# A change to a kernel

A Trainium2 kernel in raw Bass. Each change is traced through the code before it is run; then its result is given, and at the end why.

## The inputs

From the reference program:

~~~python
kernel_name = 'mk_perceiver_d2_seqx_r4_8c0ce6'
~~~

The reference program's inputs, by name, type and shape:

~~~text
x: float32 [2, 256, 256]
ctx_1024: float32 [2, 4096, 256]
mask_1x1xSxS2_ik1: int32 [1, 1, 256, 4096]
L0_xattn_wq: float32 [256, 256]
L0_xattn_wk: float32 [256, 256]
L0_xattn_wv: float32 [256, 256]
L0_xattn_wo: float32 [256, 256]
L0_xattn_rel_bias: float32 [32, 16]
L0_attn_W_in: float32 [256, 1024]
L0_attn_conv_w: float32 [512, 1, 4]
L0_attn_conv_b: float32 [512]
L0_attn_W_x: float32 [512, 33]
L0_attn_A_log: float32 [512, 16]
L0_attn_D_param: float32 [512]
L0_attn_W_out: float32 [512, 256]
L0_ffn_W_r: float32 [256, 256]
L0_ffn_W_k: float32 [256, 256]
L0_ffn_W_v: float32 [256, 256]
L0_ffn_mu_r: float32 [256]
L0_ffn_mu_k: float32 [256]
L1_xattn_Wq: float32 [256, 256]
L1_xattn_bq: float32 [256]
L1_xattn_Wk: float32 [256, 256]
L1_xattn_bk: float32 [256]
L1_xattn_Wv: float32 [256, 256]
L1_xattn_bv: float32 [256]
L1_xattn_Wo: float32 [256, 256]
L1_xattn_bo: float32 [256]
L1_attn_time_decay: float32 [256]
L1_attn_time_first: float32 [256]
L1_attn_key_w: float32 [256, 256]
L1_attn_value_w: float32 [256, 256]
L1_attn_recep_w: float32 [256, 256]
L1_attn_out_w: float32 [256, 256]
L1_ffn_w_gate: float32 [1024, 256]
L1_ffn_w_up: float32 [1024, 256]
L1_ffn_w_down: float32 [256, 1024]
~~~

## The kernel

This version passes the check below. Parts that the changes do not touch are left out, as marked.

~~~python
from contextlib import ExitStack
import numpy as np
import concourse.bass as bass
from concourse import mybir
F32 = mybir.dt.float32
BF16 = mybir.dt.bfloat16
I32 = mybir.dt.int32
ALU = mybir.AluOpType
ACT = mybir.ActivationFunctionType
AX = mybir.AxisListType
B, T, D = 2, 256, 256
S = 4096
H, DH = 16, 16
R = B * T
RT = R // 128
KC = D // 128
CH = 512
NCH = B * S // CH
HG = 4
NG = H // HG
NT = S // 128
QT = NT // 4
VW = DH + 1
ROWS = 6 * DH
KROWS = ROWS + 3
DI = 512
DC = DI // 128
# ... lines 28 to 38 left out
UNITS = 2 * HG * (S // CH)
STEPS = 2 * NG
# ... lines 41 to 45 left out
def units_at(k, j, part):
    first = sum(map(sum, UNITS_AT[OWN if j >= OWN else 0:j])) + sum(UNITS_AT[j][:part])
    first, k = (first, k + 2) if j >= OWN else (first + LEAD, k + 1)
    return [(k, first + m) for m in range(UNITS_AT[j][part] if k < STEPS else 0)]
# ... lines 50 to 53 left out
def unit(u):
    q, r = divmod(u, UNITS // 4)
    hh, r = divmod(r, 4)
    tt, c2 = divmod(r, 2)
    return q, hh, tt, 2 * q + c2
def build(nc, A, out):
    ctx = ExitStack()
    with ctx:
# ... lines 62 to 64 left out
        def sem(name):
            if name not in sems:
                sems[name] = ctx.enter_context(nc.semaphore(name))
            return sems[name]
        k_dram = [nc.dram_tensor(f"k_parts{L}", (H, 3 * DH, B * S), BF16, kind="Internal").ap() for L in range(2)]
        v_dram = [nc.dram_tensor(f"v_ones{L}", (NG, 128, B * NT * HG * VW), F32, kind="Internal").ap() for L in range(2)]
        q_dram = [nc.dram_tensor(f"q_parts{L}", (3, H * DH, R), BF16, kind="Internal").ap() for L in range(2)]
        bias_dram = nc.dram_tensor("bias_vectors", (H, 128 + 2 * VEC), F32, kind="Internal").ap()
        x = sb("x", [128, RT, D], F32)
        xn = sb("xn", [128, RT, D], F32)
        xnT = sb("xnT", [128, KC, R], F32)
        wo_pad = sb("wo_pad", [128, NG, D], F32)
        identf = sb("identf", [128, 128], F32)
        identb = sb("identb", [128, 128], BF16)
        zsel = sb("zsel", [128, HG], F32)
# ... lines 80 to 94 left out
        acoef = sb("acoef", [128, DC * NS], F32)
        Kz = [sb(f"Kz{b}", [128, HG, S], BF16) for b in range(B)]
        Tz = sb("Tz", [128, H * 3 * CH], BF16)
        Vz = sb("Vz", [128, B, NT * HG * VW], F32)
        Qz = sb("Qz", [128, H * R], BF16)
        Pz = sb("Pz", [128, 8960], F32)
        OT = sb("OT", [128, NG, R], F32)
        PS = ctx.enter_context(nc.psum_tensor("PS", [128, 8, 512], F32))
        K0, K1 = (Kz[b][:, :, :].rearrange("p h s -> p (h s)").bitcast(F32) for b in range(B))
        Vf = Vz[:, :, :].rearrange("p a b -> p (a b)")
        Qf = Qz[:, :].bitcast(F32)
# ... lines 106 to 111 left out
        def kb(s, half, part):
            o = 2048 + 1536 * s + 256 * (3 * half + part)
# ... lines 114 to 116 left out
        def vb(s):
            return Pz[:, 6144 + 1088 * s:6144 + 1088 * s + 1088].rearrange("p (g w) -> p g w", g=NG)
# ... lines 119 to 124 left out
        wx = tile3(K0, 3584, DC, 2 * NS + 1)
        wout = tile3(K0, 3716, DC, D)
        wr = tile3(Pz, 0, KC, D)
        wkey = tile3(Pz, 512, KC, D)
        wval = tile3(Pz, 1024, KC, D)
        relb = Vf[0:NB, 1600:1600 + H]
        onehot = Vf[0:NB, 1664:1664 + 2 * VEC]
        bvec = OTf[0:H, 128:128 + 2 * VEC]
        bpad = Vf[0:H, 2944:2944 + 128 + 2 * VEC]
        bias_rows = Tz[:, 0:2 * HG * RW].bitcast(F32).rearrange("p (h n) -> p h n", n=RW)
        bias_cols = Tz[:, 2 * HG * RW:2 * HG * (RW + TW)].bitcast(F32).rearrange("p (h n) -> p h n", n=TW)
        bjunk = Tz[:, 2 * HG * (RW + TW):2 * HG * (RW + TW) + 3 * CH].rearrange("p (a n) -> p a n", a=3)
        qf = [tile3(K1, 0, 2, R), tile3(Pz, 2048, 2, R)]
        qr = [tile3(K1, 1024, 2, R), tile3(Pz, 3072, 2, R)]
        qpart = [[tile3(z, o + 512 * a, 2, R // 2).bitcast(BF16) for a in range(3)] for z, o in ((K1, 2048), (Qf, 0))]
# ... lines 140 to 148 left out
        xin = K1[:, 0:DC * B * XW].rearrange("p (m b t) -> p m b t", m=DC, b=B)
        xc = tile3(K1, 2072, DC, R)
        uu = tile3(K1, 4120, DC, R)
        dt = K1[:, 6168:6680]
        abar = [PS[:, 2 + m_ % 2, :] for m_ in range(DC)]
        dbx = [tile3(Vf, 2048, DC, R), tile3(K1, 2072, DC, R)]
        res = tile3(Qf, 0, DC, R)
# ... lines 156 to 158 left out
        hc = tile3(OTf, 0, DC, R)
        bcp = Tz[0:96, 24064:24576]
        bt32 = Pz[0:32, 8320:8576].bitcast(BF16)
        yg = tile3(K1, 0, DC, R)
# ... lines 163 to 165 left out
        xr = tile3(Vf, 0, KC, R)
        xk = tile3(Vf, 1024, KC, R)
        rg = tile3(Vf, 2048, RT, D)
        ka = tile3(Qf, 0, KC, R)
        kq = tile3(Qf, 1024, KC, R)
# ... lines 171 to 192 left out
        def kv_store(e, L, i, s):
            c = 2 * i + s
            for half in range(2):
                e.wait_ge(sem(f"kv_lo{half}"), c + NCH * L + 2)
                for part in range(3):
                    dst = k_dram[L].rearrange("h (a d) s -> h a d s", a=3)[8 * half:8 * half + 8, part, :, bass.ds(c * CH, CH)]
                    e.dma_start(dst, kb(s, half, part)).then_inc(sem(f"kv_kstored{s}"), 16)
            e.wait_ge(sem("kv_vcopied"), 4 * (c + NCH * L) + 6)
            w = 4 * HG * VW
            e.dma_start(v_dram[L].rearrange("g p w -> p g w")[:, :, bass.ds(c * w, w)], vb(s))\
                .then_inc(sem(f"kv_vstored{s}"), 16)
        def kv_pe(e, L, i, s, between=None):
# ... lines 205 to 223 left out
        def kv_value_tile(s, half, st):
            t = 2 * half + st
            to = vb(s).rearrange("p g (t h w) -> p g t h w", t=4, w=VW)[:, :, t, :, 0:DH]
            return to, PS[:, 6, st * D:st * D + D].rearrange("p (g h d) -> p g h d", g=NG, d=DH)
# ... lines 228 to 234 left out
        def kv_act_values(e, L, i, s, half):
# ... lines 236 to 239 left out
            for st in range(2):
                to, of = kv_value_tile(s, half, st)
                e.activation(to, of, ACT.Identity).then_inc(sem("kv_vcopied"), 1)
# ... lines 243 to 252 left out
        def kv_dve(e, L, i, s, between=None):
            c = 2 * i + s + NCH * L
            for half in range(2):
# ... lines 256 to 268 left out
                if half == 1 and L == 0:
                    e.wait_ge(sem(f"kv_vstored{s}"), 16 * (i + NCH // 2 * L + 1))
                    e.wait_ge(sem("kv_vps"), 2 * c + 2)
                    for st in range(2):
                        to, of = kv_value_tile(s, half, st)
                        e.tensor_copy(to, of).then_inc(sem("kv_vcopied"), 1)
# ... lines 275 to 282 left out
        def kv_begin(e, L):
            for s in range(2):
                v = vb(s).rearrange("p g (t w) -> p g t w", w=VW)
                for g in range(NG):
                    e.memset(v[:, g, :, DH:VW], 1.0).then_inc(sem("kv_ones"), 1)
            e.wait_ge(sem("kv_ones"), 2 * NG * (L + 1))
# ... lines 289 to 296 left out
        def ln_dve(e, k, transposed=True):
# ... lines 298 to 303 left out
            e.tensor_scalar(vare[:, :], mv[:, :, 1], EPS, None, ALU.add).then_inc(sem("ln_var"), 1)
            e.wait_ge(sem("ln_rstd"), k + 1)
# ... lines 306 to 311 left out
        def ln_pool(e, k):
            e.wait_ge(sem("ln_var"), k + 1)
            e.tensor_tensor(rstd[:, :], vare[:, :], nhalf[:, :], ALU.pow).then_inc(sem("ln_rstd"), 1)
# ... lines 315 to 330 left out
                m.then_inc(sem("q_ps"), 1)
        def q_dve(e, L):
            for half in range(2):
                e.wait_ge(sem("q_ps"), 2 * L + half + 1)
                if L == 0:
                    mark(e.tensor_copy(qf[L][:, half, :], PS[:, 2 + half, :]))
                else:
                    mark(e.tensor_scalar(qf[L][:, half, :], PS[:, 2 + half, :], col(CBQ + half), float(DH) ** -0.5,
                                         ALU.add, ALU.mult))
            settle(e)
            e.tensor_copy(qpart[L][0], qf[L]).then_inc(sem("q_part"), 1)
            e.wait_ge(sem("q_part"), 3 * L + 1)
            link(e, e.tensor_tensor(qr[L], qf[L], qpart[L][0], ALU.subtract))
            e.tensor_copy(qpart[L][1], qr[L]).then_inc(sem("q_part"), 1)
            e.wait_ge(sem("q_part"), 3 * L + 2)
            e.tensor_tensor(qpart[L][2], qr[L], qpart[L][1], ALU.subtract).then_inc(sem("q_part"), 1)
        def q_store(e, L):
            for part in range(3):
# ... lines 349 to 359 stand in the diff
        def at_step(L, g, b, scale, more=0):
            return at_group(g, 2 * scale, (2 * NG * L + b) * scale + more)
        def at_load_keys(e, L, g, b, q):
            w = S // 4
            for rows in (3 * DH, 2 * DH, DH):
                r0 = {3: 0, 2: 3, 1: 5}[rows // DH] * DH
                src = k_dram[L][bass.ds(at_group(g, HG), HG), 0:rows, b * S + q * w:b * S + q * w + w]
                e.dma_start(Kz[b][r0:r0 + rows, :, q * w:q * w + w], src.rearrange("h r s -> r h s"))\
                    .then_inc(sem(f"at_k{b}{q}"), 16)
        def at_load_values(e, L, g, b, q):
            w = QT * HG * VW
            o = b * NT * HG * VW + q * w
            src = v_dram[L][bass.ds(at_group(g, 1), 1), :, o:o + w].rearrange("g p w -> (g p) w")
            e.dma_start(Vz[:, b, q * w:q * w + w], src).then_inc(sem(f"at_v{b}{q}"), 16)
        def at_load(e, L, g, b):
            for q in range(4):
                e.wait_ge(sem("at_pv"), at_step(L, g, b, NT, QT * (q + 1) + 4 - 2 * NT))
                at_load_keys(e, L, g, b, q)
                at_load_values(e, L, g, b, q)
        def unit_bank(k, u):
            return UBANK[bank_turn(UNITS * k + u) % 3]
        def rows_bank(k):
            return UBANK[(rows_before(k) + k) % 3]
        def at_count(L, k, scale, more=0):
            return (STEPS * L + k) * scale + more
        def at_pe_unit(e, L, k, u, bank=None):
            g, b = divmod(k, 2)
# ... lines 387 to 392 stand in the diff
                e.wait_ge(sem("at_qrows"), at_count(L, k - 1, 2, 2))
            else:
                e.wait_ge(sem("at_seen"), at_count(L, k, UNITS, u + 1 + (since < 2)))
            o = (HG * g + hh) * R + b * T + tt * 128
            e.matmul(PS[:, unit_bank(k, u) if bank is None else bank, :], Qz[0:ROWS, o:o + 128],
                     Kz[b][0:ROWS, hh, c * CH:c * CH + CH], start=True, stop=True).then_inc(sem("at_unit"), 1)
        def at_pe_rows(e, L, k):
            e.wait_ge(sem("at_mparts"), at_count(L, k, 1, 1))
            e.wait_ge(sem("at_seen"), at_count(L, 0, UNITS, rows_before(k) + 1))
            for hh in range(HG):
                p0 = 96 - 32 * (hh // 2)
                for tt in range(2):
                    o = (hh % 2) * T + tt * 128
                    m = e.matmul(PS[p0:p0 + 3, rows_bank(k), o:o + 128], mparts[:, :, 2 * hh + tt], identb[:, :],
                                 start=True, stop=True)
            m.then_inc(sem("at_rows"), 1)
        def at_pe_scores(e, L, k, i):
            g, b = divmod(k, 2)
# ... lines 411 to 413 left out
            for hh in range(HG):
                bank = 2 * (i % 2) + hh // 2
                o = (hh % 2) * T
                if L == 1 and (hh == 0 or hh == 2 and i < 2):
                    e.matmul(PS[:, bank, :].rearrange("p (h t) -> p h t", h=2), identb[:, :],
                             maskTs[:, i:i + 1, :].broadcast_to([128, 2, T]), start=True, stop=False,
                             skip_group_check=True)
                elif L == 1 and hh == 2:
                    e.wait_ge(sem("at_masked"), at_count(0, k, NT - 2, i - 1))
                q = (HG * g + hh) * R + b * T
                m = e.matmul(PS[:, bank, o:o + T], Kz[b][0:KROWS, hh, i * 128:i * 128 + 128], Qz[0:KROWS, q:q + T],
                             start=(L == 0), stop=True, skip_group_check=True)
            m.then_inc(sem("at_scores"), 1)
        def at_pe_values(e, L, k, i):
# ... lines 428 to 430 left out
            if i % QT == 0:
                e.wait_ge(sem(f"at_v{b}{i // QT}"), 16 * (NG * L + g + 1))
            e.wait_ge(sem("at_exp"), at_count(L, k, NT, i + 3))
            for hh in range(HG):
                o = (i * HG + hh) * VW
                m = e.matmul(PS[32 * hh:32 * hh + VW, 6, 0:T], Vz[:, b, o:o + VW],
                             probs(i)[:, hh * T:hh * T + T], start=(i == 0), stop=(i == NT - 1),
                             skip_group_check=True)
            m.then_inc(sem("at_pv"), 1)
        def at_pe_units(e, L, k, j, part):
            for kk, u in units_at(k, j, part):
                at_pe_unit(e, L, kk, u)
        def at_pe_step(e, L, k):
            for j in range(NT // 2):
                if j == ROWS_AT and k + 1 < STEPS:
                    at_pe_rows(e, L, k + 1)
                for part in range(2):
                    at_pe_units(e, L, k, j, part)
                    if j < NT // 2 - 1:
                        at_pe_scores(e, L, k, 2 * j + 2 + part)
                    elif k + 1 < STEPS:
                        at_pe_scores(e, L, k + 1, part)
                at_pe_units(e, L, k, j, 2)
                for part in range(2):
                    at_pe_values(e, L, k, 2 * j + part)
        def at_dve_unit(e, L, k, u, bank=None):
            g, b = divmod(k, 2)
            q, hh, tt, c = unit(u)
# ... lines 459 to 462 left out
            to = mx[:, 2 * hh + tt, c:c + 1]
            if L == 0 and c == 0:
                o = RW - CH - 128 * (1 - tt)
                e.sem_inc(sem("at_turn"), 1)
                e.tensor_tensor_reduce(bjunk[:, u % 3, :], ps, bias_rows[:, hh, o:o + CH][:, ::-1], 1.0, LOWEST,
                                       ALU.add, ALU.max, to).then_inc(sem("at_seen"), 1)
            elif L == 0:
                e.tensor_reduce(to, ps, AX.X, ALU.max).then_inc(sem("at_seen"), 1)
            else:
                e.sem_inc(sem("at_turn"), 1)
                e.tensor_tensor_reduce(junk[:, u % 3, :], ps, masks[:, tt, c * CH:c * CH + CH], 1.0, LOWEST,
                                       ALU.add, ALU.max, to).then_inc(sem("at_seen"), 1)
# ... lines 475 to 484 left out
        def at_dve_units(e, L, k, j, part):
            for kk, u in units_at(k, j, part):
                at_dve_unit(e, L, kk, u)
        def at_dve_step(e, L, k):
            for j in range(NT // 2):
                if j == OWN and k + 1 < STEPS:
                    at_dve_top(e, L, k + 1)
                for part in range(2):
                    at_dve_units(e, L, k, j, part)
                    if L == 0 and j == 0 and part == 0:
                        at_dve_bias(e, k, 2)
                    if L == 0 and j == NT // 2 - 1 and k + 1 < STEPS:
                        at_dve_bias(e, k + 1, part)
# ... lines 498 to 510 left out
        def at_act_rows(e, L, k):
            g, b = divmod(k, 2)
            e.wait_ge(sem("at_rows"), at_count(L, k, 1, 1))
            for m_ in range(2):
                p0 = 96 - 32 * m_
                o = (HG * g + 2 * m_) * R
                to = Qz[96:99, o:o + 2 * R].rearrange("p (h r) -> p h r", h=2)
                e.activation(to[:, :, b * T:b * T + T], PS[p0:p0 + 3, rows_bank(k), :].rearrange("p (h t) -> p h t", h=2),
# ... lines 519 to 555 left out
            e.sem_inc(sem("at_ocopied"), 2)
        def bias_table(g, more, width):
            of = bias_dram[bass.ds(at_group(g, HG), HG)]
            return bass.AP(of.tensor, of.offset + more, [[1, 128], [128 + 2 * VEC, HG], [1, width]])
        def bias_load_rows(e, g, first=False):
            if not first:
                e.wait_ge(sem("at_seen"), at_step(0, (g[0], g[1] - 1), 1, UNITS, UNITS // 4 + 3))
            e.dma_start(bias_rows, bias_table(g, 0, RW)).then_inc(sem("bias_rows"), 16)
        def bias_load_cols(e, g, first=False):
            if not first:
                e.wait_ge(sem("at_biased"), at_step(0, (g[0], g[1] - 1), 1, 6, 6))
            e.dma_start(bias_cols, bias_table(g, 128 + VEC + 1, TW)).then_inc(sem("bias_cols"), 16)
        def at_load_all(e, L):
            with e.Fori(1, NG) as g:
                if L == 0:
                    bias_load_rows(e, (g, 0))
                at_load(e, L, (g, 0), 0)
                if L == 0:
# ... lines 574 to 580 stand in the diff
            for u in range(DONE):
                at_pe_unit(e, L, 1, u)
            at_pe_rows(e, L, 0)
            e.wait_ge(sem("at_ones"), B * HG * (L + 1))
            for u in range(DONE, DONE + 2):
                at_pe_unit(e, L, 1, u)
            for i in range(2):
                at_pe_scores(e, L, 0, i)
            for u in range(DONE + 2, LEAD):
                at_pe_unit(e, L, 1, u)
            for k in range(STEPS):
                at_pe_step(e, L, k)
        def at_dve(e, L):
            if L == 1:
                for u in range(UNITS):
                    at_dve_unit(e, L, 0, u)
            at_dve_top(e, L, 0)
            for u in range(DONE + 2):
                at_dve_unit(e, L, 1, u)
            if L == 0:
                for i in range(2):
                    at_dve_bias(e, 0, i)
            for u in range(DONE + 2, LEAD):
                at_dve_unit(e, L, 1, u)
            for k in range(STEPS):
                at_dve_step(e, L, k)
        EARLY = (0, 1, 2)
        def early_units(do, e, i, s, cuts):
            def between(place):
                for k in range(*cuts[place:place + 2]):
                    u = UNITS // 4 * (i - 4) + 8 * s + k
                    do(e, 0, 0, u, EARLY[u % 3])
            return between
# ... lines 614 to 626 stand in the diff
            at_act_out(e, L, STEPS - 1)
        zwide = Qf[:, 0:64 * 32]
        def fin_pe(e, L):
            e.wait_ge(sem("at_ocopied"), 2 * NG * (L + 1) + 2)
            e.wait_ge(sem("ld_small"), 16 * 7)
            for g in range(NG):
                for r in range(RT):
                    o = (g * RT + r) * HG
                    m = e.matmul(PS[:, 0, o:o + HG], OT[:, g, r * 128:r * 128 + 128], zsel[:, :], start=True, stop=True)
            m.then_inc(sem("fin_z"), 1)
            e.wait_ge(sem("fin_zwide"), L + 1)
            for g in range(NG):
                for r in range(RT):
                    o = (g * RT + r) * 128
                    m = e.matmul(PS[:, 1 + g, r * 128:r * 128 + 128], zwide[:, o:o + 128], identf[:, :], start=True, stop=True)
                m.then_inc(sem("fin_zb"), 1)
            e.wait_ge(sem("fin_o"), NG * (L + 1))
            e.wait_ge(sem(f"ld_wo{L}"), 64)
            for r in range(RT):
                for g in range(NG):
                    m = e.matmul(PS[:, 5 + 2 * (r // 2), (r % 2) * D:(r % 2) * D + D], OT[:, g, r * 128:r * 128 + 128],
                                 wo_pad[:, g, :], start=(g == 0), stop=(g == NG - 1))
                m.then_inc(sem("fin_proj"), 1)
        def fin_dve(e, L):
            e.wait_ge(sem("fin_z"), L + 1)
            link(e, e.reciprocal(zr[:, :], PS[:, 0, 0:64]))
            e.tensor_copy(zwide.rearrange("p (a m) -> p a m", m=32), zr[:, :].unsqueeze(2).broadcast_to([128, 64, 32]))\
                .then_inc(sem("fin_zwide"), 1)
            for g in range(NG):
                e.wait_ge(sem("fin_zb"), NG * L + g + 1)
                i_ = e.tensor_tensor(OT[:, g, :], OT[:, g, :], PS[:, 1 + g, :], ALU.mult)
                if L == 0:
                    i_.then_inc(sem("fin_o"), 1)
                else:
                    link(e, i_)
                    e.tensor_scalar(OT[:, g, :], OT[:, g, :], col(CBV + g), None, ALU.add).then_inc(sem("fin_o"), 1)
            for rr in range(RT // 2):
                e.wait_ge(sem("fin_proj"), RT * L + 2 * rr + 2)
                xx = x[:, 2 * rr:2 * rr + 2, :]
# ... lines 666 to 677 stand in the diff
                xx = x[:, 2 * rr:2 * rr + 2, :]
                mark(e.tensor_tensor(xx, xx, PS[:, 2 + rr, :].rearrange("p (r d) -> p r d", r=2), ALU.add))
            settle(e)
        def ssm_slots(e, slot):
            with e.Fori(0, NS // 2 - 1) as i:
                slot(i, 0)
                slot(i, 1)
            slot(NS // 2 - 1, 0)
            slot(NS // 2 - 1, 1, more=False)
        def ssm_pe(e):
            e.wait_ge(sem("ln_T"), 4)
            e.wait_ge(sem("ld_mid"), 16 * 5)
            for m_ in range(2 * DC):
                if m_ >= 4:
                    e.wait_ge(sem("ssm_xr"), m_ - 3)
                for k in range(KC):
                    m = e.matmul(PS[:, (2 + m_) % 4, :], win[:, k, m_ * 128:m_ * 128 + 128], xnT[:, k, :],
                                 start=(k == 0), stop=(k == KC - 1))
                m.then_inc(sem("ssm_in"), 1)
            e.wait_ge(sem("ssm_xr"), 2 * DC)
            e.wait_ge(sem("ssm_xc"), DC)
            for k in range(DC):
                m = e.matmul(PS[:, 2, :], wx[:, k, 0:1].broadcast_to([128, 128]), xc[:, k, :],
                             start=(k == 0), stop=(k == DC - 1))
            m.then_inc(sem("ssm_zps"), 1)
            for k in range(DC):
                m = e.matmul(PS[0:2 * NS, 3, :], wx[:, k, 1:1 + 2 * NS], xc[:, k, :],
                             start=(k == 0), stop=(k == DC - 1))
# ... lines 706 to 709 left out
            for m_ in range(2):
                e.wait_ge(sem("ssm_xcd"), m_ + 1)
                e.matmul(PS[:, m_, :], identf[:, :], xcd[:, m_, :], start=True, stop=False,
                         skip_group_check=True).then_inc(sem(f"ssm_hfree{m_}"), 1)
# ... lines 714 to 717 left out
                         start=True, stop=True).then_inc(sem("ssm_b"), 1)
            def spread_c(n, more):
                e.wait_ge(sem("ssm_hc"), 4 * n + 8)
                if more:
                    e.wait_ge(sem("ssm_bcopied"), n + 3)
                e.matmul(PS[:, 7, :], bcsel[0:96, bass.ds(n + NS, 1)].broadcast_to([96, 128]), bcp,
                         start=True, stop=True).then_inc(sem("ssm_c"), 1)
            def y_sum(n):
                for m_ in range(2):
                    e.wait_ge(sem("ssm_hc"), 4 * n + m_ + 9)
                    e.matmul(PS[:, m_, :], identf[:, :], hc[:, m_, :], start=False, stop=True,
                             skip_group_check=True).then_inc(sem(f"ssm_hfree{m_}"), 1)
            def slot(i, s, more=True):
                n = 2 * i + s
                if more:
                    spread_b(n + 1)
                kv_pe(e, 1, i, s, lambda place: spread_c(n, more) if place == 1 else None)
# ... lines 735 to 742 stand in the diff
                bank = (2 + m_) % 4
                if m_ < DC:
                    e.activation(xin[:, m_, :, 3:XW], PS[:, bank, :].rearrange("p (b t) -> p b t", b=B),
                                 ACT.Identity).then_inc(sem("ssm_xr"), 1)
                else:
                    e.activation(res[:, m_ - DC, :], PS[:, bank, :], ACT.Silu).then_inc(sem("ssm_xr"), 1)
            for m_ in range(DC):
                e.wait_ge(sem("ssm_conv"), 3 * DC + m_ + 1)
                e.activation(xc[:, m_, :], xc[:, m_, :], ACT.Silu).then_inc(sem("ssm_xc"), 1)
            e.wait_ge(sem("ssm_zps"), 1)
            e.activation(tmp, PS[:, 2, :], ACT.Abs).then_inc(sem("ssm_abs"), 1)
            e.wait_ge(sem("ssm_abs"), 1)
            e.activation(tmp2, tmp, ACT.Exp, scale=-1.0).then_inc(sem("ssm_abs"), 1)
            e.wait_ge(sem("ssm_abs"), 2)
            e.activation(tmp, tmp2, ACT.Ln, bias=1.0).then_inc(sem("ssm_ln"), 1)
            e.wait_ge(sem("ssm_dt"), 1)
            e.wait_ge(sem("c_dve"), 2)
# ... lines 760 to 764 left out
            def decays(n, ms):
                for m_ in ms:
                    e.wait_ge(sem("ssm_scan"), 4 * n + m_ + 1)
                    e.activation(v3(abar[m_])[:, :, 1:T], v3(dt)[:, :, 1:T], ACT.Exp,
                                 scale=acoef[:, bass.ds(n * DC + m_, 1)]).then_inc(sem("ssm_abar"), 1)
# ... lines 770 to 785 left out
        def ssm_pool(e):
# ... lines 787 to 792 left out
            e.wait_ge(sem("ssm_uu"), DC)
            def inputs(n, s):
                for m_ in range(DC):
# ... lines 796 to 808 left out
        def ssm_dve(e):
            e.wait_ge(sem("ssm_pad"), 1)
            for j in range(4):
                for m_ in range(DC):
                    src = xin[:, m_, :, j:j + T]
                    to = xc[:, m_, :].rearrange("p (b t) -> p b t", b=B)
                    if j == 0:
                        e.wait_ge(sem("ssm_xr"), m_ + 1)
                        e.tensor_scalar(to, src, col(CW + 4 * m_), col(CB + m_), ALU.mult, ALU.add)\
                            .then_inc(sem("ssm_conv"), 1)
                    else:
                        e.wait_ge(sem("ssm_conv"), DC * (j - 1) + m_ + 1)
                        e.scalar_tensor_tensor(out=to, in0=src, scalar=col(CW + 4 * m_ + j), in1=to,
                                               op0=ALU.mult, op1=ALU.add).then_inc(sem("ssm_conv"), 1)
            for m_ in range(DC):
                to, done = (xcd[:, m_, :], "ssm_xcd") if m_ < 2 else (ysum[m_], f"ssm_hfree{m_}")
                e.wait_ge(sem("ssm_xc"), m_ + 1)
                e.tensor_scalar(to, xc[:, m_, :], col(CD + m_), None, ALU.mult).then_inc(sem(done), 1)
# ... lines 827 to 839 left out
            e.memset(PS[:, 2:4, :].rearrange("p a (b t) -> p a b t", b=B)[:, :, :, 0:1], 0.0).then_inc(sem("ssm_azero"), 1)
            for m_ in range(DC):
                e.wait_ge(sem("ssm_xc"), m_ + 1)
                e.tensor_tensor(uu[:, m_, :], xc[:, m_, :], dt, ALU.mult).then_inc(sem("ssm_uu"), 1)
            def scans(n, s):
                for m_ in range(DC):
# ... lines 846 to 849 left out
            def outputs(n, s):
                for m_ in range(DC):
# ... lines 852 to 863 left out
            for m_ in range(DC):
                e.wait_ge(sem(f"ssm_hfree{m_}"), NS + 1)
                e.tensor_tensor(yg[:, m_, :], ysum[m_], res[:, m_, :], ALU.mult).then_inc(sem("ssm_yg"), 1)
            proj_dve(e, "ssm")
# ... lines 868 to 870 left out
        def mask_load_ahead(e, i, s):
            e.wait_ge(sem("mask_done"), 2 * i + s + 1)
            mask_load(e, i + 1, s)
        def mask_dve(e, i, s):
            e.wait_ge(sem(f"mask_ld{s}"), 16 * (i + 1))
            e.tensor_scalar(maskall[:, bass.ds((2 * i + s) * 1024, 1024)], maski[s], 0.0, MASKED,
                            ALU.is_equal, ALU.mult).then_inc(sem("mask_done"), 1)
        def mix_dve(e):
# ... lines 879 to 883 left out
            for c in range(KC):
                for j, (to, mu) in enumerate(((xr, CNR), (xk, CNK))):
                    tb = to[:, c, :].rearrange("p (b t) -> p b t", b=B)
                    xb = xnT[:, c, :].rearrange("p (b t) -> p b t", b=B)
                    e.scalar_tensor_tensor(out=tb[:, :, 1:T], in0=xb[:, :, 0:T - 1], scalar=col(mu + c), in1=tb[:, :, 1:T],
                                           op0=ALU.mult, op1=ALU.add).then_inc(sem("mix_x"), 1)
            for m_ in range(2):
                e.wait_ge(sem("mix_relu"), m_ + 1)
                e.tensor_tensor(ka[:, m_, :], kq[:, m_, :], kq[:, m_, :], ALU.mult).then_inc(sem("mix_ka"), 1)
            for rr in range(RT // 2):
                e.wait_ge(sem("rows_proj"), PROJ["mix"] + 2 * rr + 2)
                e.wait_ge(sem("mix_r"), rr + 1)
                mark(e.tensor_tensor(gated[:, 2 * rr:2 * rr + 2, :], rg[:, 2 * rr:2 * rr + 2, :],
                                     PS[:, 2 + rr, :].rearrange("p (r d) -> p r d", r=2), ALU.mult))
            settle(e)
            link(e, e.tensor_tensor(x[:, :, :], x[:, :, :], gated, ALU.add))
        def mix_pe(e):
            e.wait_ge(sem("ld_mix"), 16 * 4)
            e.wait_ge(sem("mix_x"), 2 * KC)
            for m_ in range(2):
                for c in range(KC):
                    m = e.matmul(PS[:, m_, :], wkey[:, c, m_ * 128:m_ * 128 + 128], xk[:, c, :],
                                 start=(c == 0), stop=(c == KC - 1))
                m.then_inc(sem("mix_k"), 1)
            e.wait_ge(sem("kv_res1"), 2 * NCH + 1)
            e.wait_ge(sem("ssm_hc"), 4 * NS + 8)
            for r in range(RT):
                for c in range(KC):
# ... lines 912 to 919 stand in the diff
                e.activation(kq[:, m_, :], PS[:, m_, :], ACT.Relu).then_inc(sem("mix_relu"), 1)
            for rr in range(RT // 2):
                e.wait_ge(sem("mix_rps"), 2 * rr + 2)
                e.activation(rg[:, 2 * rr:2 * rr + 2, :], PS[:, (5, 7)[rr], :].rearrange("p (r d) -> p r d", r=2),
                             ACT.Sigmoid).then_inc(sem("mix_r"), 1)
        wval1 = tile3(K0, 0, KC, D)
        wrec1 = tile3(K0, 512, KC, D)
        wout1 = tile3(K0, 1024, KC, D)
        AW = T + 1
        e1, e2, e1b, e2b, rden = (tile3(K0, 1536 + 512 * j, KC, T) for j in range(5))
        pp = K0[:, 4096:4096 + KC * AW].rearrange("p (c t) -> p c t", c=KC)
        bb = K0[:, 4612:4612 + KC * AW].rearrange("p (c t) -> p c t", c=KC)
        ww = tile3(K0, 5128, KC, T)
        pmx = tile3(K0, 5640, KC, T)
        zeros = K0[:, 6152:6152 + T]
        dpb = tile3(K0, 6408, KC, T)
        den = tile3(K0, 6920, KC, T)
        aa = K1[:, 0:KC * B * AW].rearrange("p (c b t) -> p c b t", c=KC, b=B)
        rs = tile3(K1, 1032, KC, R)
        d1 = tile3(K1, 2056, KC, R)
        t1 = tile3(K1, 3080, KC, R)
        t2 = tile3(K1, 4104, KC, R)
        def fb(t):
            return t.unsqueeze(1).broadcast_to([128, B, T])
        def v3(t):
            return t.rearrange("p (b t) -> p b t", b=B)
        def tm_dve_decay(e):
            def step(i_):
                link(e, i_)
            e.wait_ge(sem("at_pv"), NT * (4 * NG - 1) + 4)
# ... lines 950 to 963 left out
            for c in range(KC):
                step(e.tensor_tensor_scan(bb[:, c, 1:AW], e1b[:, c, :], e2b[:, c, :], 0.0, ALU.mult, ALU.add))
                step(e.tensor_tensor(den[:, c, :], e1[:, c, :], bb[:, c, 0:T], ALU.mult))
                step(e.tensor_tensor(den[:, c, :], den[:, c, :], e2[:, c, :], ALU.add))
                step(e.tensor_scalar(den[:, c, :], den[:, c, :], 1e-6, None, ALU.add))
                step(e.reciprocal(rden[:, c, :], den[:, c, :]))
        def tm_act_decay(e):
            e.wait_ge(sem("tm_exponents"), 1)
            for t in (e1, e2, e1b, e2b):
                f = t.rearrange("p c t -> p (c t)")
                e.activation(f, f, ACT.Exp).then_inc(sem("tm_factors"), 1)
        def tm_pe(e):
            e.wait_ge(sem("ln_T"), 10)
            e.wait_ge(sem("ld_tm"), 48)
            for w, bank, name in ((wval1, 2, "tm_v"), (wrec1, 4, "tm_r")):
                for m_ in range(2):
                    for c in range(KC):
# ... lines 981 to 988 stand in the diff
                e.activation(rs[:, m_, :], PS[:, 4 + m_, :], ACT.Sigmoid).then_inc(sem("tm_rs"), 1)
        def tm_dve(e):
            link(e, e.memset(aa[:, :, :, 0:1], 0.0))
            for c in range(KC):
                e.wait_ge(sem("tm_v"), c + 1)
                ps = v3(PS[:, 2 + c, :])
                mark(e.tensor_tensor(v3(d1[:, c, :]), ps, fb(e2b[:, c, :]), ALU.mult))
                mark(e.tensor_tensor(v3(t2[:, c, :]), ps, fb(e2[:, c, :]), ALU.mult))
            settle(e)
            for c in range(KC):
                for b in range(B):
                    mark(e.tensor_tensor_scan(aa[:, c, b, 1:AW], e1b[:, c, :], d1[:, c, b * T:b * T + T], 0.0,
                                              ALU.mult, ALU.add))
            settle(e)
            for c in range(KC):
                mark(e.tensor_tensor(v3(t1[:, c, :]), aa[:, c, :, 0:T], fb(e1[:, c, :]), ALU.mult))
            settle(e)
            link(e, e.tensor_tensor(t1, t1, t2, ALU.add))
            for c in range(KC):
                mark(e.tensor_tensor(v3(t1[:, c, :]), v3(t1[:, c, :]), fb(rden[:, c, :]), ALU.mult))
            settle(e)
            for c in range(KC):
                e.wait_ge(sem("tm_rs"), c + 1)
                e.tensor_tensor(t1[:, c, :], t1[:, c, :], rs[:, c, :], ALU.mult).then_inc(sem("tm_w"), 1)
            proj_dve(e, "tm")
        wst = [OTf[:, :], Pz[:, 4096:6144], Pz[:, 6144:8192]]
        WQ = [("w_down", downq), ("w_gate", gateq), ("w_up", upq)]
# ... lines 1016 to 1018 left out
        def wq_act(e):
            for j in range(3):
                e.wait_ge(sem(f"wq_ld{j}"), 16)
                to = WQ[j][1].rearrange("p k n -> p (k n)")
                e.activation(to, wst[j], ACT.Abs, accum_out=wsum[:, j:j + 1]).then_inc(sem("wq_sum"), 1)
# ... lines 1024 to 1162 left out
            silu(0)
            silu(1)
            silu(2)
            hidden(0)
            silu(3)
            for r in range(RT):
                s = r % 2
                e.wait_ge(sem("ff_htps"), r + 1)
                if r >= 2:
                    e.wait_ge(sem("ff_down"), r - 1)
                e.activation(hqT[s].rearrange("p k t -> p (k t)"), PS[:, 4 * s, :].bitcast(BF16), ACT.Identity)\
                    .then_inc(sem("ff_hqT"), 1)
                if r + 1 < RT:
                    hidden(r + 1)
        @block.sync
        def _(sp):
            sp.dma_start(x[:, :, :], A["x"]).then_inc(sem("ld_x"), 16)
            kv_load(sp, 0, 0, 0)
# ... lines 1181 to 1187 stand in the diff
                if i >= 2:
                    for s in range(2):
                        sp.wait_ge(sem(f"kv_kstored{s}"), 96 * i)
                    at_load_keys(sp, 0, (0, 0), (i - 2) // 4, (i - 2) % 4)
                if i == 4:
                    bias_load_cols(sp, (0, 0), first=True)
                for s in range(2):
                    if i < NCH // 2 - 1:
                        kv_load_ahead(sp, 0, i, s)
                    kv_store(sp, 0, i, s)
                if i == 0:
                    q_store(sp, 0)
                if i == 1:
                    sp.wait_ge(sem("bias_made"), 1)
                    sp.dma_start(bias_dram, bpad).then_inc(sem("bias_stored"), 16)
            for s in range(2):
                sp.wait_ge(sem(f"kv_kstored{s}"), 96 * 9)
# ... lines 1205 to 1211 left out
            sp.wait_ge(sem("at_pv"), NT * (2 * NG - 1) + 4)
            for name, to in (("wk1", wk[1]), ("wv1", wv[1]), ("win", win), ("wx", wx), ("wout", wout)):
                sp.dma_start(to, A[name]).then_inc(sem("ld_mid"), 16)
            sp.wait_ge(sem("at_ocopied"), 2 * NG + 2)
# ... lines 1216 to 1218 left out
            for j in range(HG):
                sp.dma_start(wo_pad[32 * j:32 * j + DH, :, :], A["wo1"][j]).then_inc(sem("ld_wo1"), 16)
            mask_load(sp, 0, 0)
            mask_load(sp, 0, 1)
            with sp.Fori(0, 7) as i:
                for s in range(2):
                    kv_load_ahead(sp, 1, i, s)
                    kv_store(sp, 1, i, s)
                    mask_load_ahead(sp, i, s)
            for s in range(2):
                kv_store(sp, 1, 7, s)
            for s in range(2):
                sp.wait_ge(sem(f"kv_kstored{s}"), 96 * 17)
                sp.wait_ge(sem(f"kv_vstored{s}"), 16 * 17)
            for name, to in (("wkey", wkey), ("wr", wr), ("wval", wval), ("bo", bo_row)):
                sp.dma_start(to, A[name]).then_inc(sem("ld_mix"), 16)
            sp.dma_start(wq[1], A["wq1"]).then_inc(sem("ld_wq1"), 16)
            sp.wait_ge(sem("rows_proj"), PROJ["ssm"] + RT)
            sp.wait_ge(sem("mask_done"), 16)
            for q in range(4):
                at_load_keys(sp, 1, (0, 0), 0, q)
# ... lines 1240 to 1249 stand in the diff
            sp.wait_ge(sem("at_pv"), NT * (4 * NG - 1) + 4)
            for name, to in (("tm_val", wval1), ("tm_rec", wrec1), ("tm_out", wout1)):
                sp.dma_start(to, A[name]).then_inc(sem("ld_tm"), 16)
            for r in range(RT):
                sp.wait_ge(sem("ff_y"), r + 1)
                sp.dma_start(out[r], y[:, r, :]).then_inc(sem("stored"), 16)
            sp.wait_ge(sem("stored"), 16 * RT)
        @block.gpsimd
        def _(pool):
            kv_credits(pool)
            kv_begin(pool, 0)
            at_begin(pool)
            pool.memset(nhalf[:, :], -0.5).then_inc(sem("c_pool"), 1)
            pool.memset(onesf[:, :], 1.0).then_inc(sem("c_pool"), 1)
            pool.memset(wo_pad[:, :, :], 0.0).then_inc(sem("c_pool"), 1)
            pool.wait_ge(sem("c_pool"), 3)
            ln_pool(pool, 0)
            with pool.Fori(0, NCH // 2) as i:
                for s in range(2):
                    kv_pool(pool, 0, i, s)
            pool.wait_ge(sem("at_ocopied"), 2 * NG + 2)
            kv_begin(pool, 1)
# ... lines 1272 to 1278 stand in the diff
        @block.scalar
        def _(act):
            act.dma_start(identf[:, :], A["ident"]).then_inc(sem("ld_ident"), 16)
            act.dma_start(wq[0], A["wq0"]).then_inc(sem("ld_wq0"), 16)
            act.dma_start(wk[0], A["wk0"]).then_inc(sem("ld_wkv0"), 16)
            act.dma_start(wv[0], A["wv0"]).then_inc(sem("ld_wkv0"), 16)
            act.dma_start(relb, A["rel_bias"]).then_inc(sem("ld_small"), 16)
            act.dma_start(onehot, A["onehot"]).then_inc(sem("ld_small"), 16)
            act.dma_start(OTf[:, 0:128], A["flip"]).then_inc(sem("ld_small"), 16)
            act.dma_start(cols[:, 0:46], A["cols"]).then_inc(sem("ld_small"), 16)
            act.dma_start(zsel[:, :], A["zsel"]).then_inc(sem("ld_small"), 16)
            act.dma_start(bcself[:, :], A["bcsel"]).then_inc(sem("ld_small"), 16)
            act.dma_start(acoef[:, :], A["alog"]).then_inc(sem("ld_small"), 16)
            act.wait_ge(sem("c_pool"), 3)
            for j in range(HG):
                act.dma_start(wo_pad[32 * j:32 * j + DH, :, :], A["wo0"][j]).then_inc(sem("ld_wo0"), 16)
            ln_act(act, 0)
# ... lines 1296 to 1299 left out
            for i in range(4, 8):
                for s in range(2):
                    kv_act(act, i, s)
                    at_act_ones(act, s, i - 4)
# ... lines 1304 to 1317 left out
        def _(dve):
# ... lines 1319 to 1327 left out
            link(dve, dve.tensor_copy(bvec, PS[0:H, 0:3, :].rearrange("p a n -> p (a n)")[:, 0:2 * VEC]))
# ... lines 1329 to 1365 left out
            ln_dve(dve, 4)
            tm_dve(dve)
            ln_dve(dve, 5, transposed=False)
            ff_dve(dve)
        @block.tensor
        def _(pe):
            pe.wait_ge(sem("c_identb"), 1)
            ln_pe(pe, 0)
            q_pe(pe, 0, 0)
            pe.wait_ge(sem("ld_wkv0"), 32)
            kv_pe(pe, 0, 0, 0)
            kv_pe(pe, 0, 0, 1)
            pe.wait_ge(sem("q_part"), 1)
            pe.wait_ge(sem("ld_small"), 16 * 7)
            for bank, c in enumerate(range(0, 2 * VEC, 512)):
                w = min(512, 2 * VEC - c)
                m = pe.matmul(PS[0:H, bank, 0:w], relb, onehot[:, c:c + w], start=True, stop=True)
            m.then_inc(sem("bias_ps"), 1)
# ... lines 1384 to 1390 stand in the diff
            pe.wait_ge(sem("at_zero"), 1)
            pe.wait_ge(sem("kv_res0"), NCH + 1)
            pe.wait_ge(sem("kv_res1"), NCH + 1)
            at_pe(pe, 0)
            fin_pe(pe, 0)
            ln_pe(pe, 1)
            ssm_pe(pe)
            ln_pe(pe, 2)
            mix_pe(pe)
            ln_pe(pe, 3)
            q_pe(pe, 1, 3)
            for j in range(3):
                wq_pe(pe, j)
            pe.wait_ge(sem("at_zero"), 2)
            pe.wait_ge(sem("mask_done"), 16)
            at_pe(pe, 1)
            fin_pe(pe, 1)
            ln_pe(pe, 4)
# ... lines 1409 to 1419 left out
def kernel(**inputs):
# ... lines 1421 to 1429 left out
    def padded_bv(v):
        o = _np.zeros((4, 32, NG), _np.float32)
        o[:, 0:DH, :] = v.reshape(NG, HG, DH).transpose(1, 2, 0)
        return o.reshape(128, NG)
    def heads(w):
        return w.reshape(NG, HG, DH, D).transpose(1, 2, 0, 3)
    cols = _np.zeros((128, 46), _np.float32)
    for at, v in ((0, column(a["L0_attn_conv_b"], DC)), (4, column(a["L0_attn_D_param"], DC)),
                  (8, halves(a["L0_attn_conv_w"].reshape(DI, 4), DC).reshape(128, 16)),
# ... lines 1439 to 1448 left out
    zsel = _np.zeros((128, HG), _np.float32)
    zsel[_np.arange(HG) * 32 + DH, _np.arange(HG)] = 1.0
    arrays = {
# ... lines 1452 to 1461 left out
        "alog": halves(a["L0_attn_A_log"], DC).transpose(0, 2, 1).reshape(128, NS * DC),
        "wq0": halves(a["L0_xattn_wq"], KC), "wk0": halves(a["L0_xattn_wk"], KC), "wv0": halves(a["L0_xattn_wv"], KC),
        "wo0": heads(a["L0_xattn_wo"]),
        "win": halves(a["L0_attn_W_in"], KC), "wx": halves(a["L0_attn_W_x"], DC), "wout": halves(a["L0_attn_W_out"], DC),
        "wr": halves(a["L0_ffn_W_r"].T, KC), "wkey": halves(a["L0_ffn_W_k"].T, KC), "wval": halves(a["L0_ffn_W_v"].T, KC),
# ... lines 1467 to 1484 left out
    return r.results[0]["out_rows"].reshape(B, T, D)
~~~

## The check

Each version is built for the chip and then run in the instruction-level simulator with its race detector on. The run must end, and the outputs must be finite and agree with the reference within bounds. A version can fail by a data race, a semaphore race, a deadlock, NaN or inf, wrong values, a read of memory that it has not written, or a refusal by the build. The simulator fills memory that was never written with NaN and refuses most reads of bytes that still belong to an earlier tile.

## Change 1, to the kernel above

~~~diff
--- before.py
+++ after.py
@@ -349,11 +349,12 @@
                 e.wait_ge(sem("q_part"), 3 * L + part + 1)
                 e.dma_start(q_dram[L][part].rearrange("(h p) r -> p h r", h=2), qpart[L][part])\
                     .then_inc(sem("q_stored"), 16)
-        def q_load(e, L):
+        def q_load(e, L, g):
             e.wait_ge(sem("q_stored"), 3 * 16 * (L + 1))
             for rows, part in enumerate([0, 0, 0, 1, 1, 2]):
-                e.dma_start(Qz[DH * rows:DH * rows + DH, :].rearrange("p (h r) -> p h r", h=H),
-                            q_dram[L][part].rearrange("(h d) r -> d h r", d=DH)).then_inc(sem("q_loaded"), 16)
+                to = Qz[DH * rows:DH * rows + DH, HG * R * g:HG * R * g + HG * R].rearrange("p (h r) -> p h r", h=HG)
+                of = q_dram[L][part, HG * DH * g:HG * DH * g + HG * DH, :].rearrange("(h d) r -> d h r", d=DH)
+                e.dma_start(to, of).then_inc(sem(f"q_loaded{g}"), 16)
         UBANK = (4, 5, 7)
         def at_group(g, scale, more=0):
             return g[0] * scale + (g[1] * scale + more)
@@ -387,6 +388,8 @@
             q, hh, tt, c = unit(u)
             if u % (UNITS // 4) == 0:
                 e.wait_ge(sem(f"at_k{b}{q}"), 48 * (NG * L + g + 1))
+            if b == 0 and u == 0:
+                e.wait_ge(sem(f"q_loaded{g}"), 6 * 16 * (L + 1))
             n = UNITS * k + u
             since = (n - DONE) % UNITS if n >= UNITS + DONE else UNITS
             if since == 2:
@@ -574,7 +577,6 @@
                     bias_load_cols(e, (g, 0))
                 at_load(e, L, (g, 0), 1)
         def at_pe(e, L):
-            e.wait_ge(sem("q_loaded"), 6 * 16 * (L + 1))
             if L == 1:
                 for u in range(UNITS):
                     at_pe_unit(e, L, 0, u)
@@ -614,13 +616,12 @@
         def at_act_ones(e, b, hh):
             e.activation(Kz[b][ROWS:KROWS, hh, :], onesf[ROWS:KROWS, 0:1].broadcast_to([3, S]), ACT.Identity)\
                 .then_inc(sem("at_ones"), 1)
+        def at_pool_ones(e, b):
+            e.wait_ge(sem("rows_proj"), PROJ["ssm"] + RT)
+            e.wait_ge(sem("mask_done"), 16)
+            for hh in range(HG):
+                e.memset(Kz[b][ROWS:KROWS, hh, :], 1.0).then_inc(sem("at_ones"), 1)
         def at_act(e, L):
-            if L == 1:
-                e.wait_ge(sem("rows_proj"), PROJ["ssm"] + RT)
-                e.wait_ge(sem("mask_done"), 16)
-                for hh in range(HG):
-                    for b in range(B):
-                        at_act_ones(e, b, hh)
             at_act_rows(e, L, 0)
             for k in range(STEPS):
                 at_act_step(e, L, k)
@@ -666,12 +667,14 @@
                 mark(e.tensor_tensor(xx, xx, PS[:, 5 + 2 * rr, :].rearrange("p (r d) -> p r d", r=2), ALU.add))
             settle(e)
         PROJ = {"ssm": 0, "mix": RT, "tm": 2 * RT}
-        def proj_pe(e, lhs, w, n):
-            for r in range(RT):
-                for m_ in range(n):
+        def proj_pe(e, lhs, w, n, ready, count):
+            for m_ in range(n):
+                e.wait_ge(sem(ready), count + m_ + 1)
+                for r in range(RT):
                     m = e.matmul(PS[:, 2 + r // 2, (r % 2) * D:(r % 2) * D + D], lhs(m_, r), w[:, m_, :],
-                                 start=(m_ == 0), stop=(m_ == n - 1))
-                m.then_inc(sem("rows_proj"), 1)
+                                 start=(m_ == 0 and r % 2 == 0), stop=(m_ == n - 1), skip_group_check=True)
+                    if m_ == n - 1:
+                        m.then_inc(sem("rows_proj"), 1)
         def proj_dve(e, name):
             for rr in range(RT // 2):
                 e.wait_ge(sem("rows_proj"), PROJ[name] + 2 * rr + 2)
@@ -735,8 +738,7 @@
                 y_sum(n)
             spread_b(0)
             ssm_slots(e, slot)
-            e.wait_ge(sem("ssm_yg"), DC)
-            proj_pe(e, lambda m_, r: yg[:, m_, r * 128:r * 128 + 128], wout, DC)
+            proj_pe(e, lambda m_, r: yg[:, m_, r * 128:r * 128 + 128], wout, DC, "ssm_yg", 0)
         def ssm_act(e):
             for m_ in range(2 * DC):
                 e.wait_ge(sem("ssm_in"), m_ + 1)
@@ -912,8 +914,7 @@
                     m = e.matmul(PS[:, (5, 7)[r // 2], (r % 2) * D:(r % 2) * D + D], xr[:, c, r * 128:r * 128 + 128],
                                  wr[:, c, :], start=(c == 0), stop=(c == KC - 1))
                 m.then_inc(sem("mix_rps"), 1)
-            e.wait_ge(sem("mix_ka"), 2)
-            proj_pe(e, lambda m_, r: ka[:, m_, r * 128:r * 128 + 128], wval, KC)
+            proj_pe(e, lambda m_, r: ka[:, m_, r * 128:r * 128 + 128], wval, KC, "mix_ka", 0)
         def mix_act(e):
             for m_ in range(2):
                 e.wait_ge(sem("mix_k"), m_ + 1)
@@ -981,8 +982,7 @@
                         m = e.matmul(PS[:, bank + m_, :], w[:, c, m_ * 128:m_ * 128 + 128], xnT[:, c, :],
                                      start=(c == 0), stop=(c == KC - 1))
                     m.then_inc(sem(name), 1)
-            e.wait_ge(sem("tm_w"), 2)
-            proj_pe(e, lambda m_, r: t1[:, m_, r * 128:r * 128 + 128], wout1, KC)
+            proj_pe(e, lambda m_, r: t1[:, m_, r * 128:r * 128 + 128], wout1, KC, "tm_w", 0)
         def tm_act(e):
             for m_ in range(2):
                 e.wait_ge(sem("tm_r"), m_ + 1)
@@ -1181,7 +1181,8 @@
             kv_load(sp, 0, 0, 1)
             for i in range(NCH // 2):
                 if i == 2:
-                    q_load(sp, 0)
+                    for g in range(NG):
+                        q_load(sp, 0, g)
                 if i == 3:
                     sp.wait_ge(sem("bias_stored"), 16)
                     bias_load_rows(sp, (0, 0), first=True)
@@ -1240,10 +1241,12 @@
             for j in range(3):
                 wq_load(sp, j)
             q_store(sp, 1)
-            q_load(sp, 1)
+            q_load(sp, 1, 0)
             for q in range(4):
                 at_load_values(sp, 1, (0, 0), 0, q)
                 at_load_keys(sp, 1, (0, 0), 1, q)
+            for g in range(1, NG):
+                q_load(sp, 1, g)
             for q in range(4):
                 at_load_values(sp, 1, (0, 0), 1, q)
             at_load_all(sp, 1)
@@ -1272,7 +1275,9 @@
             ln_pool(pool, 1)
             ssm_pool(pool)
             ln_pool(pool, 2)
+            at_pool_ones(pool, 0)
             ln_pool(pool, 3)
+            at_pool_ones(pool, 1)
             wq_pool(pool)
             ln_pool(pool, 4)
             ln_pool(pool, 5)
@@ -1384,7 +1389,6 @@
             with pe.Fori(1, 4) as i:
                 for s in range(2):
                     kv_pe(pe, 0, i, s)
-            pe.wait_ge(sem("q_loaded"), 6 * 16)
             for i in range(4, 8):
                 for s in range(2):
                     kv_pe(pe, 0, i, s, early_units(at_pe_unit, pe, i, s, (0, 2, 4, 6, 8)))
~~~

### Trace

1. Hunks in order.
- `q_load` takes `g`: six DMAs per group into `Qz` rows 0:96, columns 2048g to 2048g+2048, from `q_dram` rows 64g to 64g+64, on new semaphores `q_loaded{g}`.
- `at_pe_unit` gains a wait on `q_loaded{g}` for `b == 0 and u == 0`.
- `at_pe` loses its wait on `q_loaded`.
- The layer 1 writes of ones into `Kz[b][96:99]` move from ScalarE (`at_act`) to GpSimd (`at_pool_ones`, memset), with both waits; semaphore `at_ones`.
- `proj_pe` swaps its loops, waits per `m_`, and changes `start`; banks 2 and 3, `rows_proj`.
- `ssm_pe`, `mix_pe`, `tm_pe` pass `ssm_yg`, `mix_ka`, `tm_w` in place of their single waits.
- Sync queue: four `q_load` calls for layer 0; for layer 1, group 0 early and groups 1 to 3 after the key loads.
- Pool queue: `at_pool_ones(pool, 0)` after `ln_pool(pool, 2)`, `at_pool_ones(pool, 1)` after `ln_pool(pool, 3)`.
- TensorE loses `wait_ge(sem("q_loaded"), 6 * 16)` before the early units.

2. Shapes of `q_load`. HG·R = 2048 and HG·DH = 64. For g = 3 the columns are 6144:8192 of 8192 and the rows 192:256 of 256. Both sides are [16, 4, 512], and head `HG*g+hh` lands at `(HG * g + hh) * R`, where the matmuls read it. Each semaphore gains 96 per layer, so the waits 96 and 192 need every DMA of that group.

3. Is every group waited on before its first read? UNITS = 64. For layer 0 the early units start at i = 4, s = 0, k = 0, so u = 16·0 + 0 = 0 with step 0: the wait on `q_loaded0` replaces the removed one. For layer 1, `at_pe` starts with `at_pe_unit(e, L, 0, 0)` and waits for 192. Steps k = 2, 4, 6 begin at u = 0 through `units_at` (`first = 0`, `k + 2` at `j = OWN`). Steps k = 1, 3, 5, 7 reuse the group of the step before, already waited on in TensorE's own stream. `at_pe_scores` of step k needs the rows of step k, which come after its units. `k` is a Python integer, so the semaphore name forms. ScalarE writes `Qz[96:99]`, partitions the loads do not touch.

4. Do the later loads of groups 1 to 3 overwrite live data? They issue after the `q_stored` wait that guarded the old whole load, so they start no earlier than before. `Qf` tenants (`qpart[1]`, `ka`, `kq`) are finished by then. `at_load_all` follows them on the sync queue, and they wait on nothing from attention: no cycle.

5. Accumulation in `proj_pe`. For m_ = 0, r = 0 writes bank 2 columns 0:256 with `start`, clearing the bank's written-bits; r = 1 writes 256:512 without `start`, finds the bits clear and overwrites. r = 2 and 3 do the same in bank 3. Later `m_` accumulate. The Trainium skill, "PSUM — Partial Sum Buffer", gives this as a working idiom: start only on the first matmul in the bank, with disjoint columns. `rows_proj` still gains 4 per call, in order r = 0..3. `proj_dve` reads bank 2 at count 2 while TensorE writes only bank 3.

6. Earlier start in `ssm_pe`. After `ssm_yg >= 1` TensorE writes banks 2 and 3, which held `abar`. The first `yg` product follows all `scans` and `outputs` on VectorE and waits for `ssm_hfree0 >= NS + 1`, which comes from the last `y_sum`, itself behind `ssm_hc`. The last scan reading `abar` feeds those outputs; its waits are in left-out lines. Could the remaining `yg` products read bank 2 or 3 while TensorE writes there? They read `ysum[m_]`, whose definition is left out. `y_sum` puts sums 0 and 1 in banks 0 and 1. Sums 2 and 3 cannot share banks 2 and 3 with `abar`, which lives there through the whole scan. `yg[:, m_]` is read only after `ssm_yg >= m_ + 1`.

7. Earlier start in `mix_pe`. After `mix_ka >= 1`, banks 2 and 3 are written. ScalarE at that time reads bank 1 (Relu) and banks 5 and 7 (Sigmoid); VectorE works on `ka` and `kq` in SBUF. The prior reader of banks 2 and 3, `proj_dve(e, "ssm")`, ends in `settle(e)` ahead of `mix_dve`. No overlap arises.

8. Earlier start in `tm_pe`. `tm_dve` reads banks 2 and 3 into `d1` and `t2`, then calls `settle(e)`, well before the first `tm_w` increment. ScalarE's `rs` reads banks 4 and 5. The projection is clear of both.

9. The memsets. `Kz[b][96:99, hh, :]` is bf16 SBUF, starting at partition 96, legal for GpSimd, which needs no PSUM here. Count: layer 0 gives 8 from ScalarE, layer 1 now 4 + 4 from GpSimd, meeting `at_ones >= 16`. All layer 0 increments were consumed by the wait for 8 long before.

10. `at_pool_ones(pool, 0)` writes all of `Kz[0]` partitions 96 to 98, aliased as `K0` (`wx`, `wout`, mask data). It waits for `rows_proj >= 4` and `mask_done >= 16`, the same waits ScalarE had and the same that guard `at_load_keys(sp, 1, (0, 0), 0, q)` into `Kz[0]`. The old ScalarE position also followed `mix_act`, whose tiles (`xr`, `xk`, `rg`, `ka`, `kq`, `wr`, `wkey`, `wval`) lie in `Vf`, `Qf`, `Pz`. `tm_dve_decay` and `ld_tm` use `K0` only after `at_pv` of layer 1. Blocking the pool here: `ln_pool(pool, 2)` already follows `proj_dve` of ssm, and `mask_done` comes from the ssm slots, so both waits are met without pool work.

11. `at_pool_ones(pool, 1)` writes `Kz[1]`, aliased as `K1`: `xin`, `xc`, `uu`, `dt`, `dbx[1]`, `yg`. `yg` is read by the ssm projection, covered by `rows_proj >= 4`. It also follows `ln_pool(pool, 3)`, whose `ln_var` wait comes after `mix_dve` ends. Does the query path of layer 1 use `K1`? `qf[1]` and `qr[1]` are in `Pz`, `qpart[1]` in `Qf`, so no. `gated`, `downq`, `gateq`, `upq`, `masks` are defined in left-out lines. Placing b = 1 after `ln_pool(pool, 3)` covers any mix tile in `K1`. The key loads write rows 0:96, disjoint from 96:99. `wq_pool` follows and is only delayed.

12. Forecast. No printed line shows a fault. The riskiest new accesses are the earlier projection into banks 2 and 3 in `ssm_pe`, closed by `e.wait_ge(sem(ready), count + m_ + 1)` behind the `ssm_hfree` waits, and the GpSimd memsets over the `K0`/`K1` aliases, closed by the `rows_proj` and `mask_done` waits and the `ln_var` wait. The version is expected to pass; the remaining risk is a data race on an alias defined in left-out lines.

Verdict before the run: it passes the check (chance of passing: 77 in 100).

### Result

The version failed with a data race.

~~~text
RaceCondition: Serialization hazard (Pool instruction with Q7 core 6 writing SBUF partitions 96-111 then Pool instruction with Q7 core 0 writing SBUF partitions 96-111): the earlier instruction is Pool instruction #172 and engine Pool is only synchronized with Pool instructions through #171 when the current instruction issues; two Q7 cores both reading, or both writing, the same 16 SBUF partitions at the same time can corrupt data and hang the Pool engine (seen on trn2 hardware). Make the Pool engine wait for the earlier instruction's completion before it issues the current one.
Earlier instruction:
I-1635 :  PL TensorTensor wait:S[ln_var]>=3 out=[dt.float32@rstd_set:[[4, 128], [1, 4]]] in=[dt.float32@vare_set:[[4, 128], [1, 4]], dt.float32@nhalf_set:[[4, 128], [1, 4]]] op=AluOpType.pow  update:S[ln_rstd]++1
Current instruction:
I-1638 :  PL Memset wait:S[mask_done]>=16 out=[dt.bfloat16@Kz0_set+1572864:[[16384, 3], [1, 4096]]] mode=Const constant=16256  update:S[at_ones]++1
~~~

## Why change 1 failed

Another version passed the same check. Against the failing version:

~~~diff
--- before.py
+++ after.py
@@ -619,8 +619,9 @@
         def at_pool_ones(e, b):
             e.wait_ge(sem("rows_proj"), PROJ["ssm"] + RT)
             e.wait_ge(sem("mask_done"), 16)
-            for hh in range(HG):
-                e.memset(Kz[b][ROWS:KROWS, hh, :], 1.0).then_inc(sem("at_ones"), 1)
+            e.wait_ge(sem("ln_rstd"), 3 + b)
+            e.memset(Kz[b][ROWS:KROWS, :, :], 1.0).then_inc(sem("at_ones"), HG)
+            e.wait_ge(sem("at_ones"), B * HG + HG * (b + 1))
         def at_act(e, L):
             at_act_rows(e, L, 0)
             for k in range(STEPS):
~~~

The pool queue now runs `ln_pool(pool, 2)` and then `at_pool_ones(pool, 0)`. I-1635 (`ln_var>=3`) is the `tensor_tensor` writing `rstd` on 128 partitions; core 6 serves partitions 96-111. I-1638 is the first memset of `Kz[0][96:99]` (offset 1572864 = 96 × 16384), which the message assigns to core 0. Its waits, `rows_proj` and `mask_done`, say nothing of `ln_rstd`, so #172 is not known complete.

The deciding rule comes from the message: two Q7 cores must not both write the same 16 partitions at once, even in different tensors. The Trainium skill, "GPSIMD Engine Reference", says consecutive Pool instructions are no barrier between cores. In the passing kernel ScalarE wrote these ones, so `ln_pool` had no such neighbour.

The repair's `e.wait_ge(sem("ln_rstd"), 3 + b)` waits for `ln_pool` 2 or 3 to complete. The closing `at_ones` wait (12, then 16) holds the next Pool instruction, which likely guards the reverse pair (not run). These are real orderings, not silencing. The message reports corruption and hangs on trn2; a chip was not run.

The trace in hindsight. Step 9 opened with "starting at partition 96, legal for GpSimd" and counted `at_ones`; steps 10 and 11 checked the other tenants of the `K0`/`K1` bytes and whether the pool could block. No step asked whether the Pool instruction before the memset had completed when the memset issued. Step 10 even noted "`ln_pool(pool, 2)` already follows `proj_dve` of ssm", using it only against deadlock, and assumed that disjoint tensors on one queue need no wait.

The printed code showed the gap: `ln_pool` ends in a Pool write of `rstd` (128 partitions in the message) that increments `ln_rstd`, the next line is `at_pool_ones(pool, 0)`, a 3-partition write starting at partition 96, and `at_pool_ones` has no wait on `ln_rstd`. The skill's warning that consecutive Pool instructions are no barrier between cores was a reason to make that check, though it asks for a wait only before a read of what another core wrote. Step 12 is false in calling the memsets "closed by the `rows_proj` and `mask_done` waits and the `ln_var` wait": those do not order them after the `ln_pool` write of `rstd` just before them. Its "No printed line shows a fault" is false for the same reason, and step 11's "`wq_pool` follows and is only delayed" took queue order as enough without checking for a wait. The counts of steps 2, 3, 5 and 9 recount correctly.

To carry over. When a write moves onto GpSimd and covers a partition range that starts above 0, check the Pool instructions before and after it that touch the same 16-partition group, in any tensor, and look for what makes the Pool engine wait for the earlier one's completion, such as a wait on its completion semaphore; queue order is not that wait.
